# A change to a kernel

A Trainium2 kernel in raw Bass. Each change is traced through the code before it is run; then its result is given, and at the end why.

## The inputs

From the reference program:

~~~python
kernel_name = 'mk_prb_d1_jaxref_r8_0222c1'
~~~

The reference program's inputs, by name, type and shape:

~~~text
L0_attn_q_input: float32 [4, 512, 256]
L0_attn_Wq: float32 [256, 256]
L0_attn_bq: float32 [256]
L0_attn_Wk: float32 [16, 256]
L0_attn_bk: float32 [16]
L0_attn_Wv: float32 [16, 256]
L0_attn_bv: float32 [16]
L0_attn_Wo: float32 [256, 256]
L0_attn_bo: float32 [256]
L0_ffn_w_router: float32 [256, 32]
L0_ffn_corr_bias: float32 [32]
L0_ffn_gate_w: float32 [32, 256, 176]
L0_ffn_up_w: float32 [32, 256, 176]
L0_ffn_down_w: float32 [32, 176, 256]
L0_ffn_sh_gate_w: float32 [256, 352]
L0_ffn_sh_up_w: float32 [256, 352]
L0_ffn_sh_down_w: float32 [352, 256]
~~~

## The kernel

This version passes the check below. Parts that the changes do not touch are left out, as marked.

~~~python
from contextlib import ExitStack
import numpy as np
import concourse.bass as bass
from concourse import mybir
F32 = mybir.dt.float32
BF16 = mybir.dt.bfloat16
F16 = mybir.dt.float16
U32 = mybir.dt.uint32
I32 = mybir.dt.int32
ALU = mybir.AluOpType
ACT = mybir.ActivationFunctionType
AX = mybir.AxisListType.X
P = 128
B, T, D = 4, 512, 256
NTOK = B * T
# ... lines 16 to 24 stand in the diff
VRK = K0 + HD
LAST = 2
NPB = 3
# ... lines 28 to 35 stand in the diff
ROUNDS = NSLOT // RS
assert NSLOT % RS == 0
TOKEN = D + E
ROW = TOKEN + 4
HUGE = 3e38
BIG = 1e30
EPS = 1e-5
SCALE = 0.25
ST_GROUP = 4
NG = NH // ST_GROUP
NPX = 4
NXN = 8
NY = 6
# ... lines 49 to 53 left out
SH = ((0, P), (P, P), (2 * P, 2 * M - 2 * P))
DIES = ((18, 21), (21, 25), (25, 27), (27, 30), (30, 31), (31, 32))
NPAD = 4
EARLY_ROUTING, EARLY_CLEARS = 10, 18
CLEARED = (NSLOT + NPAD - 1) // NPAD
COPIED = 4
ZEROED = NTOK // (NPAD * P)
INITS = COPIED + SUB * 2 + 2 * (SUB - 1) * ZEROED + IT
NIX = 2
NCP = 2
# ... lines 64 to 66 left out
class Once:
    def __init__(self, eng):
        self.eng, self.top = eng, {}
    def wait_ge(self, sem, value):
        if value > self.top.get(id(sem), 0):
            self.top[id(sem)] = value
            self.eng.wait_ge(sem, value)
class Chain:
    def __init__(self, sem):
        self.sem, self.n = sem, 0
    def mark(self, ins):
        ins.then_inc(self.sem, 1)
        self.n += 1
        return self.n
class Plan:
    def __init__(self):
        self.steps, self.nth, self.kinds = [], {}, {}
        self.used, self.last_of = {}, [None] * 8
        self.count = [0] * 9
        self.before = {}
# ... lines 87 to 90 left out
    def bank(self, key, *banks, speaker=None):
        self.before[key] = [u for u in dict.fromkeys(self.last_of[k] for k in banks) if u]
        speaker = banks[0] if speaker is None else speaker
        self.count[speaker] += 1
        self.used[key] = (speaker, self.count[speaker])
        for k in banks:
            self.last_of[k] = self.used[key]
# ... lines 98 to 128 left out
def attend_steps(streams):
    out, late, due = [], None, []
    for b in range(B):
# ... lines 132 to 139 left out
        for g in range(NG):
            for j in range(IT):
# ... lines 142 to 148 left out
                if late is not None:
                    out.append(("PV", *late))
                    if late[2] == IT - 1:
                        due = [[("heads", *late[:2])], []]
                        if late[1] == NG - 1:
                            due += [[("attT", late[0], 0)], [("attT", late[0], 1)]]
                filler()
                late = (b, g, j)
            if b + 2 < B:
                out.append(("stack", b + 2, g))
        assert done == [len(s) for _, _, s in streams[b]], (b, done)
    return out + [("PV", *late)]
def slots_of(j, n):
    return range(RS * j + 2 * n, RS * j + 2 * n + 2) if 0 <= j < ROUNDS else ()
def pairs_of(j):
    return range(2 * j, 2 * j + 2) if 0 <= j < ROUNDS else ()
def make_plan():
    steps = [("stats", 0), ("stats", 1), ("norm", 0), ("rows_act", 0), ("stats", 2), ("norm", 1), ("rows_act", 1),
             ("stats", 3)]
    first = [(0, KC), (0, 0), (0, 1)]
    steps += [("proj1", *u) for u in first] + [("norm", 2), ("norm", 3), ("rows", 2), ("rows", 3), ("stats", 4), ("stats", 5)]
    steps += [("proj2", *u) for u in first] + [("gate", 0, 0), ("up", 0, 0), ("norm", 4), ("rows", 4), ("stats", 6)]
    steps += [("proj3", *u) for u in first] + [("stack", 0, 0), ("gate", 0, 1), ("up", 0, 1), ("norm", 5), ("rows", 5)]
    steps += [("stats", 7), ("norm", 6), ("rows", 6), ("norm", 7), ("rows", 7), ("gated", 0, 0), ("gated", 0, 1), ("masks",)]
# ... lines 173 to 187 left out
    streams = [
        [(0, 36, max_steps(1) + [("clamp", 1)]), (37, 38, [("mrows", 1)]), (39, 40, [("max_out", 1)]), (1, 42, routing[EARLY_ROUTING:]),
         (2, 36, merged(merged(clears[EARLY_CLEARS:], [("copy", n) for n in range(COPIED)]),
                        [("zero", n) for n in range(2 * ZEROED)]))],
        [(0, 36, max_steps(2) + [("clamp", 2)]), (37, 38, [("mrows", 2)]), (39, 40, [("max_out", 2)]), (14, 46, [("down", 0, i) for i in range(IT)]),
         (3, 48, sends[:third]), (8, 48, load_steps(0, DIES[0][0]))],
        [(0, 36, max_steps(3) + [("clamp", 3)]), (37, 38, [("mrows", 3)]), (39, 40, [("max_out", 3)]), (14, 40, [("down", 1, i) for i in range(IT)]),
         (0, 48, sends[third:2 * third]), (43, 44, load_steps(*DIES[0]))],
        [(14, 26, [("down", 2, i) for i in range(IT)]), (0, 28, sends[2 * third:]), (1, 2, load_steps(*DIES[1])),
         (14, 15, load_steps(*DIES[2])), (27, 28, load_steps(*DIES[3])), (35, 36, load_steps(*DIES[4])),
         (16, 17, [("spread",)]), (20, 21, [("experts",)]), (38, 39, [("first_rows",)]), (46, 47, load_steps(*DIES[5]))],
    ]
    steps += attend_steps(streams)
    steps += [("sa", 0), ("heads", B - 1, NG - 1), ("sa", 1), *[("sb", i) for i in range(RS)],
              ("attT", B - 1, 0), ("attT", B - 1, 1)]
    plan = Plan()
    scores = maxes = singles = firsts = 0
    for kind, *a in steps:
        plan.add(kind, *a)
        if kind == "norm":
            for t in (2 * a[0], 2 * a[0] + 1):
                plan.bank(("norm", t), t % (4 if t < 8 else 2))
        elif kind in ("proj1", "values", "gate", "up"):
            plan.bank(("proj" if kind == "proj1" else kind, *a), 4 + firsts % 4)
            firsts += 1
        elif kind == "maxu" and a[0] == 0:
            plan.bank(("maxu", *a), 2 * (maxes % 2), 2 * (maxes % 2) + 1)
            maxes += 1
        elif kind in ("sa", "sb"):
            plan.bank((kind, *a), 2 * (kind == "sb") + a[0] % 2)
        elif kind in ("maxu", "down", "attT", "totals", "ranks", "experts"):
            plan.bank((kind, *a), S_BANKS[singles % 2])
            singles += 1
        elif kind in ("mrows", "heads"):
            plan.bank((kind, *a), X_BANK)
        elif kind == "S":
            plan.bank(("S", *a), 2 * (scores % 2), 2 * (scores % 2) + 1)
            scores += 1
        elif kind == "PV" and a[2] == 0:
            plan.bank(("O", a[0], a[1]), O_BANK, speaker=HEADS_SUM)
    for j in range(ROUNDS + 1):
        for n in range(2):
# ... lines 230 to 236 stand in the diff
            plan.bank(("sc", p), 4 + p % 2)
    for n in range(IT // 2):
        plan.bank(("tail", n), n)
    return plan
def build(nc, x, first, proj, tables, shared, sdn, wts, out):
    plan = make_plan()
    nth, used, before = plan.nth, plan.used, plan.before
    with ExitStack() as ctx:
        def sb(name, shape, dt=F32):
            return ctx.enter_context(nc.sbuf_tensor(name, shape, dt))
        def sbv(name, shape, dt=F32):
            return sb(name, shape, dt)[tuple(slice(None) for _ in shape)]
        def sem(name):
            return ctx.enter_context(nc.semaphore(name))
        def sems(name, n):
            return [sem(f"{name}{i}") for i in range(n)]
        weights = sb("weights", [P, E * WCOL])
        top = [E * WCOL - 37288]
        def carve(shape, dt=F32, parts=P):
            n = int(np.prod(shape))
            words = (n * mybir.dt.size(dt) + 31) // 32 * 8
            v = weights[0:parts, top[0]:top[0] + words]
# ... lines 259 to 266 left out
        def parted(whole, shapes):
            at, views = 0, []
            for shape in shapes:
                n = int(np.prod(shape))
                v = whole[:, at:at + n]
                views.append(v.rearrange("p (a b) -> p a b", b=shape[-1]) if len(shape) > 1 else v)
                at += n
            assert at == whole.shape[1]
            return views
        xnT = sb("xnT", [P, KC, NTOK])
        attT = sb("attT", [P, KC, NTOK])
        first_sb = sb("first_sb", [P, P + 8 + SUB + 1 + E])
        id_sb, col_sb, sub_sb, part_sb, iota_sb = parted(first_sb, ((P,), (8,), (SUB,), (1,), (E,)))
        ecol = sbv("ecol", [P, SUB])
        shared_sb = sb("shared_sb", [P, D + KC * D + KC * 4 * M])
        bo_sb, wo_sb, sgu_sb = parted(shared_sb, ((D,), (KC, D), (KC, 4 * M)))
        last_hidden = sbv("last_hidden", [P, len(SH), T])
        first_k = sbv("first_k", [P, T], BF16)
# ... lines 285 to 288 left out
        v_sb = sbv("v_sb", [P, NT, 2 * HD])
# ... lines 290 to 293 left out
        erow = slot_rows[0:1, 0:SUB * P].bitcast(I32).rearrange("p (q s) -> p q s", q=SUB)
        eid = slot_rows[:, SUB * P:SUB * P + NSLOT]
# ... lines 296 to 305 left out
        pexp_first = [carve([2, T]) for _ in range(NPX)]
# ... lines 307 to 334 left out
        ecmp = carve([SUB, E])
        ntile_raw = carve([2, E])
        assert top[0] >= DIES[0][0] * WCOL
        dies = []
        def until(start, *key):
            dies.append((start, top[0], key))
# ... lines 341 to 344 left out
        until(start, "down", 1, IT - 1)
# ... lines 346 to 349 left out
        ks = [first_k, carve([T], BF16), carve([T], BF16)]
        xn = carve([NXN, D])
        until(start, "attT", 2, 1)
        start = top[0]
        hidden += [carve([len(SH), T]), last_hidden]
        until(start, "down", 2, IT - 1)
# ... lines 356 to 359 left out
        assert top[0] == E * WCOL
        early_rows = attT[:, 0, 0:2 * T].rearrange("p (a b) -> p a b", a=2)
        o_sb = [xn[:, 0:4, :].rearrange("p (a b) d -> p a (b d)", a=2)] * (B - 1) + [early_rows]
        att = [xn[:, 4:8, :]] * (B - 1) + [attT[:, 1, 0:2 * T].rearrange("p (a b) -> p a b", a=IT)]
        sgu_flat = sgu_sb.rearrange("p a b -> p (a b)")
        ores = [sgu_flat[:, i * D:(i + 1) * D] for i in range(NOB)]
        pexp_later = [xnT[:, :, i * T:(i + 1) * T] for i in range(NPX)]
        slot_at = [0]
        xflat = xnT[:, :, :].rearrange("p a b -> p (a b)")
        def slot_view(n):
            v = xflat[:, slot_at[0]:slot_at[0] + n]
            slot_at[0] += n
            return v
# ... lines 373 to 387 stand in the diff
        k_d = nc.dram_tensor("k_d", [B, 3, HD, T], BF16).ap()
        xg_d = nc.dram_tensor("xg_d", [CLEARED * NPAD * P, ROW], F32).ap()
        acc_d = [nc.dram_tensor(f"acc_d{i}", [SUB * FULL, D], F32).ap() for i in range(2)]
        x_v = x.rearrange("(t p) d -> p t d", p=P)
        filled, emptied = sems("filled", 8), sems("emptied", 9)
        x_in = sems("x_in", len(X_CUTS))
        first_in, proj_in, tables_in, shared_in, sdn_in = [
            sem(n) for n in ("first_in", "proj_in", "tables_in", "shared_in", "sdn_in")]
        row_out, qk_out, max_in = sems("row_out", 4), sems("qk_out", NPB), sems("max_in", 2)
        stacked = [sems(f"stacked{b}_", NG) for b in range(B)]
        comb_out, init_in, cleared = sem("comb_out"), sem("init_in"), sem("cleared")
# ... lines 399 to 405 stand in the diff
        stats_done, rstd_done, norm_done, values_done = sem("stats_done"), sem("rstd_done"), sem("norm_done"), sem("values_done")
        high_done, mid_done = sem("high_done"), sem("mid_done")
        rest_done = {"dve": sem("rest_dve"), "pool": sem("rest_pool")}
        low_done = {"dve": sem("low_dve"), "pool": sem("low_pool")}
        clamp_done, mpart_done, pv_done = sem("clamp_done"), sem("mpart_done"), sem("pv_done")
        pairs_ready, gtop_done, masked_ready, mtop_done, selb_ready, comb_ready = [
            sem(n) for n in ("pairs_ready", "gtop_done", "masked_ready", "mtop_done", "selb_ready", "comb_ready")]
        ntile_done, below_ready, below_done, ends_ready, offs_ready = [
            sem(n) for n in ("ntile_done", "below_ready", "below_done", "ends_ready", "offs_ready")]
        slot_experts_done, spread_ready, places_ready, places_done, tokens_ready = [
            sem(n) for n in ("slot_experts_done", "spread_ready", "places_ready", "places_done", "tokens_ready")]
        pad_ready, sigmoid_done, silu_done = [sem(n) for n in ("pad_ready", "sigmoid_done", "silu_done")]
        proj_units = [s[1:] for s in plan.steps if s[0] == "proj1"]
        score_units = [s[1:] for s in plan.steps if s[0] == "S"]
# ... lines 420 to 435 left out
        def piece(h):
            return slice(h * NT * D // PIECES, (h + 1) * NT * D // PIECES)
        def part_of(a, q):
            n = SUB * a + q
            return weights[:, n * NT * D:(n + 1) * NT * D]
        def tokens_of(rows, h, n=1):
            b, t = TAIL_ORDER[h // 2], h % 2 * IT // 2
            return rows[b * T:(b + 1) * T, :].rearrange("(p t) d -> p (t d)", t=IT)[:, t * D:(t + n * IT // 2) * D]
        def load_parts(eng, w, q):
            for a in (1, 0):
                last = max(i for i in range(NSLOT) if acc_of(i) == a)
                w.wait_ge(added[last % NY], 16 * (last // NY + 1))
                k, n = used["sd", NSLOT - 1]
# ... lines 449 to 452 left out
        def sync_program(eng):
# ... lines 454 to 456 left out
            def rows(g):
# ... lines 458 to 468 left out
            def stack(b, g):
                heads = slice(0, NH)
# ... lines 471 to 473 left out
                if b >= 2:
                    heads = slice(g * ST_GROUP, (g + 1) * ST_GROUP)
# ... lines 476 to 494 left out
            def load(n):
                if n == 0:
                    for i in range(NPB):
                        w.wait_ge(qk_out[i], 16 * len(proj_units) // NPB)
                    k, m = used["up", B - 1, len(SH) - 1]
# ... lines 500 to 504 left out
                    w.wait_ge(init_in, 16 * INITS)
                    w.wait_ge(cleared, 16 * CLEARED)
                for start, end, key in dies:
                    if start < (n + 1) * WCOL and end > n * WCOL:
                        k, m = used[key]
                        w.wait_ge(filled[k], m)
                cols = slice(n * WCOL, (n + 1) * WCOL)
                eng.dma_start(weights[:, cols], wts[:, cols]).then_inc(loaded, 16)
            def store(b, i):
                k, n = used["down", b, i]
# ... lines 515 to 517 left out
            def load_rows(j):
# ... lines 519 to 521 left out
                elif j == 1:
                    w.wait_ge(pv_done, B * NG * IT)
                else:
# ... lines 525 to 527 left out
                    w.wait_ge(weight_done, j - 1)
                eng.dma_start(xg[j % 2], xg_d[RS * j * P:RS * (j + 1) * P, :].rearrange("(s p) c -> p s c", p=P)
                              ).then_inc(gathered[j % 2], 16)
            for kind, *a in plan.steps:
                if kind == "rows":
                    rows(*a)
# ... lines 534 to 539 left out
                elif kind == "copy":
                    r = slice(a[0] * NTOK // COPIED, (a[0] + 1) * NTOK // COPIED)
                    eng.dma_start(acc_d[1][r, :], x[r, :]).then_inc(init_in, 16)
                    if a[0] < 2:
                        for q in range(SUB):
                            eng.dma_start(acc_d[a[0]][q * FULL + NTOK:(q + 1) * FULL, :],
                                          pad_sb[:, 0, 0:D]).then_inc(init_in, 16)
                    t = (B - 1) * IT + a[0]
                    w.wait_ge(shared_in, 16)
                    eng.dma_start(acc_d[0][t * P:(t + 1) * P, :], bo_sb).then_inc(init_in, 16)
                elif kind == "zero":
                    at = FULL + a[0] // 2 * NPAD * P
                    eng.dma_start(acc_d[a[0] % 2][at:at + NPAD * P, :].rearrange("(p i) c -> p i c", i=NPAD),
                                  pad_sb[:, :, 0:D]).then_inc(init_in, 16)
# ... lines 554 to 561 left out
                elif kind == "down":
                    store(*a)
                elif kind == "first_rows":
# ... lines 565 to 572 left out
        def scalar_program(eng):
# ... lines 574 to 576 left out
            load_const(first_sb[:, :], first, first_in)
            load_const(proj_sb, proj, proj_in)
            def turned_tokens(g):
                for t in (2 * g, 2 * g + 1):
                    k, n = used["norm", t]
                    w.wait_ge(filled[k], n)
                    eng.copy(xnT[:, :, t * P:(t + 1) * P],
                             bank[:, k, 0:D].rearrange("p (a b) -> p a b", a=KC)).then_inc(emptied[k], 1)
            def rows(g):
# ... lines 586 to 589 left out
            def split_high(b, c):
# ... lines 591 to 603 left out
                else:
# ... lines 605 to 608 left out
                    eng.copy(vr_sb[0:HD + E, b % 2, :], bank[0:HD + E, k, :]).then_inc(emptied[k], 1)
                w.wait_ge(emptied[k], n)
                w.wait_ge(qk_out[i], 16 * (u // NPB))
                eng.copy(parts_sb[r:r + m, i, 0, :], q3).then_inc(high_done, 1)
            def split_mid(b, c):
# ... lines 614 to 616 left out
                eng.copy(parts_sb[r:r + m, i, 1, :], q32[r:r + m, i, :]).then_inc(mid_done, 1)
            def logits(b):
# ... lines 619 to 622 left out
                eng.copy(scores[:, b * IT:(b + 1) * IT, :], vr[:, :, HD:HD + E]).then_inc(emptied[k], 1)
            def sigmoids():
                k, n = used["values", B - 1]
# ... lines 626 to 639 left out
            def head_rows(b, g):
                at = b * NG + g
                if at >= 2:
                    k2, n2 = used["heads", (at - 2) // NG, (at - 2) % NG]
                    w.wait_ge(filled[k2], n2)
                w.wait_ge(pv_done, nth["PV", b, g, IT - 1])
                eng.copy(o_sb[b][:, g % 2, :], bank[:, O_BANK, :]).then_inc(emptied[HEADS_SUM], 1)
            def turned_heads(b, half):
                k, n = used["attT", b, half]
                w.wait_ge(filled[k], n)
                eng.copy(attT[:, :, b * T + half * 2 * P:b * T + (half + 1) * 2 * P].rearrange("p c (i t) -> p i c t", t=P),
# ... lines 651 to 665 left out
            def pair_turned(p):
# ... lines 667 to 671 left out
                eng.copy(xgT[p % 2], bank[:, k, :].rearrange("p (s a b) -> p s a b", s=2, a=KC)).then_inc(emptied[k], 1)
            def slot_silu(i):
                k, n = used["sb", i]
                if i >= 2:
                    k2, n2 = used["sb", i - 2]
                    w.wait_ge(emptied[k2], n2)
                w.wait_ge(filled[k], n)
                eng.activation(sg[i % 2], bank[:, k, 0:M], ACT.Silu).then_inc(silu_done, 1)
# ... lines 680 to 696 stand in the diff
                    if a[0] == 0:
                        load_const(shared_sb[:, :], shared, shared_in)
                    elif a[0] == 1:
                        load_const(tables_sb, tables, tables_in)
                        load_const(sdn_sb[:, :, :], sdn, sdn_in)
                elif kind == "rows_act":
                    rows(*a)
                elif kind == "proj1":
# ... lines 705 to 707 left out
                elif kind == "masks":
                    w.wait_ge(tables_in, 16)
                    eng.copy(mask_sb, masks32).then_inc(mask_ready, 1)
# ... lines 711 to 720 left out
                elif kind == "attT":
# ... lines 722 to 725 left out
                    max_rows(*a)
                elif kind == "sa":
                    pair_turned(*a)
                elif kind == "sb":
                    slot_silu(*a)
            for j in range(ROUNDS + 1):
                for n in range(2):
                    for i in slots_of(j, n) if j else ():
# ... lines 734 to 739 stand in the diff
                    pair_turned_hidden(p)
            load_parts(eng, w, 1)
        def vector_program(eng):
            w, own = Once(eng), Chain(dve_step)
            for i in range(3):
                eng.memset(ks[i][96:128, :], 1.0).then_inc(dve_ready, 1)
            own.mark(eng.memset(pad_flat, 0.0))
            def constants_ready():
# ... lines 748 to 763 left out
            def normalize(g):
                for t in (2 * g, 2 * g + 1):
# ... lines 766 to 771 left out
                    eng.tensor_scalar(xn[:, t % NXN, :], xin[:, t, :], mv[:, t, 0:1], rstd[:, t:t + 1],
                                      ALU.subtract, ALU.mult).then_inc(norm_done, 1)
# ... lines 774 to 785 left out
            def values(b):
# ... lines 787 to 790 left out
                eng.tensor_tensor(v_sb[:, b * IT:(b + 1) * IT, 0:HD], vr[:, :, 0:HD],
# ... lines 792 to 802 left out
            def clamp(b):
                k, n = used[max_steps(b)[-1]]
                w.wait_ge(emptied[k], n)
                eng.tensor_scalar(mx[:, b % 2], mx[:, b % 2], -BIG / 10, -1.0, ALU.max, ALU.mult).then_inc(clamp_done, 1)
            def max_parts(b):
                k, n = used["mrows", b]
                i, rows = b % 2, NH * IT
                w.wait_ge(filled[k], n)
                eng.tensor_copy(mrow[0:rows, 0, :], bank[0:rows, k, 0:P]).then_inc(emptied[k], 1)
# ... lines 812 to 814 left out
                own.mark(eng.tensor_copy(mpart[0:rows, i, 0, :], mrow[0:rows, 0, :]))
                w.wait_ge(dve_step, own.n)
                own.mark(eng.tensor_tensor(mrow[0:rows, 1, :], mrow[0:rows, 0, :], mpart[0:rows, i, 0, :], ALU.subtract))
                w.wait_ge(dve_step, own.n)
                own.mark(eng.tensor_copy(mpart[0:rows, i, 1, :], mrow[0:rows, 1, :]))
                w.wait_ge(dve_step, own.n)
                eng.tensor_tensor(mpart[0:rows, i, 2, :], mrow[0:rows, 1, :], mpart[0:rows, i, 1, :],
                                  ALU.subtract).then_inc(mpart_done, 1)
            def heads(b, g):
# ... lines 824 to 830 left out
                if 0 < b < B - 1:
                    k2, n2 = used["attT", b - 1, 1]
                    w.wait_ge(filled[k2], n2)
                w.wait_ge(dve_step, own.n)
                eng.tensor_tensor(att[b][:, :, g * 64:g * 64 + 64].rearrange("p i (h c) -> p i h c", h=ST_GROUP),
                                  o4[:, :, :, 0:HD], lrec[:, s].unsqueeze(3).to_broadcast([P, IT, ST_GROUP, HD]),
                                  ALU.mult).then_inc(emptied[k], 1)
# ... lines 838 to 849 left out
            def ranks():
# ... lines 851 to 855 left out
                own.mark(eng.tensor_scalar(ntile_raw[:, 0], cnt, (SR - 1) / 2, 1.0 / SR, ALU.add, ALU.mult))
# ... lines 857 to 860 left out
            def slot_experts():
                w.wait_ge(ends_ready, 1)
                w.wait_ge(first_in, 16)
                for q in range(SUB):
# ... lines 865 to 867 left out
                own.mark(eng.tensor_reduce(ecol[:, 0:SUB], ecmp, AX, ALU.add))
                w.wait_ge(dve_step, own.n)
                eng.tensor_scalar(ecol[:, 0:SUB], ecol[:, 0:SUB], float(E - 1), None, ALU.min).then_inc(slot_experts_done, 1)
            def spread_experts():
                w.wait_ge(slot_experts_done, 1)
                eng.tensor_copy(spread.rearrange("p (q r) -> p q r", q=SUB),
                                ecol[:, 0:SUB].unsqueeze(2).to_broadcast([P, SUB, SR])).then_inc(spread_ready, 1)
            def expert_numbers():
                k, n = used["experts",]
                w.wait_ge(filled[k], n)
                eng.tensor_copy(erow, bank[0:1, k, 0:SUB * P].rearrange("p (q s) -> p q s", q=SUB))
                eng.tensor_copy(eid, bank[:, k, SUB * P:SUB * P + NSLOT]).then_inc(emptied[k], 1)
            def places(n):
                k6 = slice(0, TOPK)
# ... lines 882 to 889 left out
            def gated(b, c):
# ... lines 891 to 894 left out
                eng.tensor_tensor(hidden[b][0:m, c, :], sh_act[0:m, u % 2, :], bank[0:m, k2, :],
                                  ALU.mult).then_inc(emptied[k2], 1)
            def with_bias(b, i):
                k, n = used["down", b, i]
                t = b * IT + i
                w.wait_ge(stored[t % NOB], 16 * (t // NOB))
                w.wait_ge(shared_in, 16)
                w.wait_ge(filled[k], n)
                eng.tensor_tensor(ores[t % NOB], bank[:, k, 0:D], bo_sb, ALU.add).then_inc(emptied[k], 1)
            def slot_gated(i):
                k, n = used["sb", i]
                if i >= RS:
# ... lines 907 to 913 stand in the diff
                    w.wait_ge(added[i % NY], 16 * (i // NY + 1))
                eng.tensor_scalar(index[:, j % NIX, :], xg[j % 2][:, :, TOKEN].bitcast(U32), part_sb, None, ALU.add)
                own.mark(eng.tensor_tensor(weight[:, j % NIX, :, 0:E], iota_sb.unsqueeze(1).to_broadcast([P, RS, E]),
                                           eid[:, RS * j:RS * (j + 1)].unsqueeze(2).to_broadcast([P, RS, E]), ALU.is_equal))
                w.wait_ge(dve_step, own.n)
                own.mark(eng.tensor_tensor(weight[:, j % NIX, :, 0:E], weight[:, j % NIX, :, 0:E],
                                           xg[j % 2][:, :, D:TOKEN], ALU.mult))
                w.wait_ge(dve_step, own.n)
                eng.tensor_reduce(weight[:, j % NIX, :, E], weight[:, j % NIX, :, 0:E], AX, ALU.add).then_inc(weight_done, 1)
            second = {}
            def second_gate_up(i):
                if i == 0:
                    k2, n2 = used["experts",]
                    w.wait_ge(emptied[k2], n2)
                    k2, n2 = used["down", B - 2, IT - 1]
                    w.wait_ge(filled[k2], n2)
                    for t in range((B - 1) * IT):
                        w.wait_ge(stored[t % NOB], 16 * (t // NOB + 1))
                    w.wait_ge(loaded, 16 * E)
                second[i] = eng.value_load(erow[0:1, 1, i:i + 1]) & (E - 1)
                if i >= NCP:
                    k, n = used["sb", i - NCP]
                    w.wait_ge(filled[k], n)
                eng.tensor_copy(second_gu[i % NCP], weights[:, bass.ds(second[i] * WCOL, GU)].rearrange(
                    "p (a b) -> p a b", a=KC)).then_inc(second_gu_done, 1)
            def second_down(i):
                if i == 1:
                    k, n = used["attT", B - 1, 1]
                    w.wait_ge(filled[k], n)
# ... lines 943 to 949 stand in the diff
                    statistics(*a)
                elif kind == "norm":
                    normalize(*a)
                elif kind == "proj2" and sub_by[tuple(a)] == "dve":
                    split_rest(*a)
                elif kind == "proj3" and sub_by[tuple(a)] == "dve":
                    split_low(*a)
# ... lines 957 to 988 left out
                elif kind == "experts":
# ... lines 990 to 995 left out
                elif kind == "down":
# ... lines 997 to 1002 left out
            for j in range(ROUNDS + 1):
                for n in range(2):
                    for i in slots_of(j, n) if j else ():
# ... lines 1006 to 1008 left out
                    for i in slots_of(j - 1, 1) if n == 0 else ():
# ... lines 1010 to 1012 left out
                for i in slots_of(j, 0):
                    second_down(i)
            def add_parts(a, h):
                w.wait_ge(part_in[a * PIECES + h // (a + 1) * (a + 1)], 16 * SUB)
                return eng.tensor_tensor(part_of(a, 0)[:, piece(h)], part_of(a, 0)[:, piece(h)], part_of(a, 1)[:, piece(h)], ALU.add)
            for h in range(PIECES):
                own.mark(add_parts(1, h))
                if TAIL_ORDER[h // 2] == B - 1:
# ... lines 1021 to 1029 left out
        def gpsimd_program(eng):
            w, own = Once(eng), Chain(pool_step)
            eng.memset(half_neg, -0.5).then_inc(pool_ready, 1)
            for v, value in ((v_sb, 1.0), (sfc, HUGE), (masked, HUGE), (gsum, HUGE), (comb_flat, 0.0)):
                eng.memset(v, value).then_inc(pool_ready, 1)
            def deviations(g):
                ts = slice(2 * g, 2 * g + 2)
# ... lines 1037 to 1060 left out
            def group_mask():
# ... lines 1062 to 1064 left out
                own.mark(eng.tensor_scalar(gsel[:, :, 0:G], gsel[:, :, 0:G], -1.0, BIG, ALU.add, ALU.mult))
# ... lines 1066 to 1068 left out
            def combine():
# ... lines 1070 to 1073 left out
                eng.tensor_tensor(comb[:, :, 0:E], sel, scores, ALU.mult).then_inc(comb_ready, 1)
            def offsets():
                w.wait_ge(ntile_done, 1)
                eng.tensor_tensor(cmp_a, ltri_sb, ntile.unsqueeze(1).to_broadcast([P, E, E]), ALU.mult).then_inc(below_ready, 1)
                w.wait_ge(below_done, 1)
                eng.tensor_tensor(ends, offs, ntile, ALU.add).then_inc(ends_ready, 1)
                eng.tensor_scalar(offs, offs, float(SR), 1.0, ALU.mult, ALU.add).then_inc(offs_ready, 1)
            def places():
# ... lines 1082 to 1086 left out
                eng.tensor_tensor(pos, pos, sel, ALU.mult).then_inc(places_ready, 1)
# ... lines 1088 to 1097 left out
            for kind, *a in plan.steps:
                if kind == "stats":
                    if a[0] == 1:
                        deviations(0)
                        w.wait_ge(proj_in, 16)
                        eng.tensor_scalar(bq_sb, bq_sb, SCALE, None, ALU.mult).then_inc(bias_ready, 1)
# ... lines 1104 to 1123 left out
            def add(i):
                a, y = acc_of(i), i % NY
                k, n = used["sd", i]
                if i < 2:
                    w.wait_ge(init_in, 16 * INITS)
# ... lines 1129 to 1132 left out
                if j is not None:
                    w.wait_ge(added[j % NY], 16 * (j // NY + 1))
                w.wait_ge(emptied[k], n)
                eng.indirect_dma_start(
                    out=acc_d[a][:, :], out_offset=bass.IndirectOffsetOnAxis(ap=index[:, i // RS % NIX, i % RS:i % RS + 1], axis=0),
                    in_=ys[y], in_offset=None, compute_op=ALU.add).then_inc(added[y], 16)
            for i in range(NSLOT):
                add(i)
        def tensor_program(eng):
# ... lines 1142 to 1152 left out
            def project(b, c):
                k, n = used["proj", b, c]
                rows, r0 = (P, 0) if c < KC else (HD, K0)
# ... lines 1156 to 1176 left out
            def scores_by_row(b, i, h0, nh, pair):
                key = ("maxu", b, i, h0, nh, pair)
# ... lines 1179 to 1194 left out
            def turn_max(b):
# ... lines 1196 to 1199 left out
                eng.transpose(bank[0:NH * IT, k, 0:P], mx[:, b % 2].rearrange("p h i -> p (h i)"),
                              id_sb).then_inc(filled[k], 1)
            def scores_by_key(b, g, j, half):
# ... lines 1203 to 1209 left out
                for p in range(2):
                    for m in range(per):
                        h = g * ST_GROUP + heads[p * per + m]
                        eng.matmul(bank[:, k + p, m * wide:(m + 1) * wide], ks[b % 3][0:99, c0:c0 + P],
                                   qs[b % 2][0:99, h, c0:T], start=True, stop=True, skip_group_check=True)
                        ins = eng.matmul(bank[:, k + p, m * wide:m * wide + P], mask_sb[:, 0, :], mask_sb[:, 2, :],
                                         start=False, stop=True, skip_group_check=True)
                ins.then_inc(filled[k], 1)
            def weigh_values(b, g, j):
# ... lines 1219 to 1223 left out
                for h in range(ST_GROUP):
# ... lines 1225 to 1227 left out
                    at = heads.index(h)
                    w.wait_ge(emptied[k2], n2)
                    ins = eng.matmul(bank[32 * h:32 * h + 32, O_BANK, c0:T], v_sb[:, b * IT + j, :],
                                     pexp_of(b, px_of[b, g, j, half])[:, at // per, at % per * wide:(at % per + 1) * wide],
                                     start=(j == 0), stop=True, skip_group_check=True)
                ins.then_inc(pv_done, 1)
            def turn_heads(b, g):
# ... lines 1235 to 1239 left out
                for i in range(IT):
                    ins = eng.transpose(bank[:, k, i * P:(i + 1) * P], o_sb[b][:, g % 2, i * P:(i + 1) * P], id_sb)
                ins.then_inc(filled[k], 1)
            def turn_attention(b, half):
                k, n = used["attT", b, half]
                for k2, n2 in before["attT", b, half]:
# ... lines 1246 to 1248 left out
                for i in range(2 * half, 2 * half + 2):
                    for c in range(KC):
                        ins = eng.transpose(bank[:, k, ((i % 2) * KC + c) * P:((i % 2) * KC + c + 1) * P],
                                            att[b][:, i, c * P:(c + 1) * P], id_sb)
# ... lines 1253 to 1259 left out
            def ranks():
# ... lines 1261 to 1263 left out
                eng.matmul(bank[:, k, :], mask_sb[:, 3, :], selb2, start=True, stop=True, skip_group_check=True)
                for t in range(NT - 1):
                    m = NT - 1 - t
                    ins = eng.matmul(bank[:, k, (t + 1) * E:].rearrange("p (t e) -> p t e", e=E), mask_sb[:, 4, :],
                                     selb[:, t, :].unsqueeze(1).to_broadcast([P, m, E]), start=False, stop=True,
                                     skip_group_check=True)
                ins.then_inc(filled[k], 1)
            def expert_row():
                k, n = used["experts",]
                for k2, n2 in before["experts",]:
                    w.wait_ge(emptied[k2], n2)
                w.wait_ge(spread_ready, 1)
                for q in range(SUB):
                    eng.matmul(bank[0:1, k, q * P:(q + 1) * P], ecol[:, q:q + 1], id_sb, start=True, stop=True)
                eng.transpose(bank[:, k, SUB * P:(SUB + 1) * P], spread, id_sb).then_inc(filled[k], 1)
            def gate_up(half, b, c):
                at, m = SH[c]
                at += 2 * M if half == "up" else 0
# ... lines 1282 to 1285 left out
                for i in range(KC):
                    ins = eng.matmul(bank[0:m, k, :], sgu_sb[:, i, at:at + m], xnT[:, i, b * T:(b + 1) * T],
                                     start=(i == 0), stop=(i == KC - 1))
                ins.then_inc(filled[k], 1)
            def shared_rows(b, tokens, out_rows, first):
                for c, (_, m) in enumerate(SH):
                    k2, n2 = used["up", b, c]
                    w.wait_ge(emptied[k2], n2)
                    eng.matmul(out_rows, hidden[b][0:m, c, tokens], sdn_sb[0:m, c, :],
                               start=first and c == 0, stop=False, skip_group_check=True)
            def attended_rows(b, tokens, out_rows):
                k2, n2 = used["attT", b, 1]
                w.wait_ge(emptied[k2], n2)
                for c in range(KC):
                    ins = eng.matmul(out_rows, attT[:, c, b * T:(b + 1) * T][:, tokens], wo_sb[:, c, :],
                                     start=False, stop=(c == KC - 1), skip_group_check=True)
                return ins
            def down(b, i):
                k, n = used["down", b, i]
                for k2, n2 in before["down", b, i]:
                    w.wait_ge(emptied[k2], n2)
                w.wait_ge(sdn_in, 16)
                tokens = slice(i * P, (i + 1) * P)
                shared_rows(b, tokens, bank[:, k, 0:D], True)
                attended_rows(b, tokens, bank[:, k, 0:D]).then_inc(filled[k], 1)
            def last_down(n):
# ... lines 1312 to 1314 left out
                for i in range(2):
                    tokens = slice(2 * n + i, T, IT)
                    shared_rows(B - 1, tokens, bank[:, k, i * D:(i + 1) * D], i == 0)
                    ins = attended_rows(B - 1, tokens, bank[:, k, i * D:(i + 1) * D])
                ins.then_inc(filled[k], 1)
            def pair_turn(p):
# ... lines 1321 to 1325 left out
                for m in range(2):
                    for c in range(KC):
                        ins = eng.transpose(bank[:, k, (KC * m + c) * P:(KC * m + c + 1) * P],
                                            xg[j % 2][:, 2 * p % RS + m, c * P:(c + 1) * P], id_sb)
                ins.then_inc(filled[k], 1)
            expert = {}
            def slot_gate_up(i):
                k, n = used["sb", i]
                if i == 0:
                    k2, n2 = used["experts",]
                    w.wait_ge(emptied[k2], n2)
                    w.wait_ge(loaded, 16 * E)
                expert[i] = eng.value_load(erow[0:1, 0, i:i + 1]) & (E - 1)
# ... lines 1339 to 1342 left out
                w.wait_ge(second_gu_done, i + 1)
                rows = xgT[i // 2 % 2][:, i % 2]
                for c in range(KC):
                    eng.matmul(bank[0:SR, k, 0:2 * M], rows[:, c, 0:SR],
                               weights[:, bass.ds(expert[i] * WCOL + c * 2 * M, 2 * M)],
                               start=(c == 0), stop=(c == KC - 1), skip_group_check=True)
                    ins = eng.matmul(bank[SR:P, k, 0:2 * M], rows[:, c, SR:P], second_gu[i % NCP][:, c, :],
                                     start=(c == 0), stop=(c == KC - 1), skip_group_check=True)
                ins.then_inc(filled[k], 1)
            def pair_turn_hidden(p):
# ... lines 1353 to 1382 stand in the diff
                elif kind == "proj1":
                    project(*a)
                elif kind == "values":
                    turn_values(*a)
                elif kind == "maxu":
                    scores_by_row(*a)
                elif kind == "mrows":
# ... lines 1390 to 1396 left out
                elif kind == "attT":
# ... lines 1398 to 1402 left out
                elif kind == "experts":
# ... lines 1404 to 1406 left out
                elif kind == "down":
                    down(*a)
                elif kind == "sa":
                    pair_turn(*a)
                elif kind == "sb":
                    slot_gate_up(*a)
            for j in range(ROUNDS + 1):
# ... lines 1414 to 1421 stand in the diff
                    pair_turn_hidden(p)
            for n in range(IT // 2):
                last_down(n)
        block = ctx.enter_context(nc.Block())
        block.sync(sync_program)
        block.scalar(scalar_program)
        block.vector(vector_program)
        block.gpsimd(gpsimd_program)
        block.tensor(tensor_program)
def chunked(a, k):
    return np.ascontiguousarray(a.reshape(k, a.shape[0] // k, -1).transpose(1, 0, 2))
def side_by_side(*parts):
    return np.concatenate([p.reshape(P, -1) for p in parts], 1)
def constants():
    p = np.arange(P)
    ident = np.eye(P, dtype=np.float32)
    masks = np.ones((P, 5, P), np.float32)
    masks[:, 0] = np.eye(P)
    masks[:, 1] = np.where(p[None, :] < p[:, None], 0.0, -BIG)
    masks[:, 2] = masks[:, 1].T
    masks[:, 3] = p[:, None] < p[None, :]
    jc = np.broadcast_to(np.arange(NT, dtype=np.float32) * P, (P, E, NT))
    ltri = np.broadcast_to((np.arange(E)[None, :] < np.arange(E)[:, None]).astype(np.float32), (P, E, E))
    col = np.zeros((P, 8), np.float32)
    col[:, 0] = p
    col[:, 4:8] = NTOK + (4 * p[:, None] + np.arange(NPAD)) % P
    subs = SUB * p[:, None] + np.arange(SUB)
    part = p // SR * FULL
    iota = np.broadcast_to(np.arange(E), (P, E))
    col = side_by_side(col, subs, part, iota).astype(np.float32)
    return dict(ident=ident, masks=masks, jc=jc, ltri=ltri, col=col)
def kernel(**inputs):
    import concourse.bacc as bacc
    from concourse.bass_utils import run_bass_kernel_spmd
    a = {k.removeprefix("L0_").removeprefix("attn_").removeprefix("ffn_"): np.asarray(v) for k, v in inputs.items()}
# ... lines 1457 to 1464 stand in the diff
        x=a["q_input"].reshape(NTOK, D),
        first=side_by_side(c["ident"], c["col"]),
        proj=side_by_side(chunked(a["Wq"].reshape(NH, HD, D).transpose(1, 0, 2).reshape(D, D).T, KC),
                          chunked(np.concatenate([a["Wv"].T, a["w_router"],
                                                  np.zeros((D, K0 - HD - E), np.float32), a["Wk"].T], 1), KC),
                          a["bq"].reshape(NH, HD).T.reshape(KC, P).T,
                          np.tile(a["bk"], P // HD), rows(a["bv"]), rows(a["corr_bias"])),
        tables=side_by_side(c["jc"], c["ltri"], c["masks"]),
        shared=side_by_side(rows(a["bo"]), chunked(a["Wo"].T, KC),
                            chunked(np.concatenate([a["sh_gate_w"], a["sh_up_w"]], 1), KC)),
        sdn=chunked(np.concatenate([a["sh_down_w"], np.zeros((len(SH) * P - 2 * M, D), np.float32)], 0), len(SH)), wts=wts)
    arrays = {f"in_{k}": np.ascontiguousarray(v) for k, v in arrays.items()}
    nc = bacc.Bacc("TRN2", target_bir_lowering=False, num_devices=1, dynamic_dma_scratch_size=8192)
    args = [nc.dram_tensor(k, v.shape, mybir.dt.from_np(v.dtype), kind="ExternalInput").ap()
# ... lines 1479 to 1482 left out
    return r.results[0]["out_y"].reshape(B, T, D)
~~~

## The check

Each version is built for the chip and then run in the instruction-level simulator with its race detector on. The run must end, and the outputs must be finite and agree with the reference within bounds. A version can fail by a data race, a semaphore race, a deadlock, NaN or inf, wrong values, a read of memory that it has not written, or a refusal by the build. The simulator fills memory that was never written with NaN and refuses most reads of bytes that still belong to an earlier tile.

## Change 1, to the kernel above

~~~diff
--- before.py
+++ after.py
@@ -16,9 +16,11 @@
 NT = NTOK // P
 IT = T // P
 KC = D // P
+SUB = 2
+SR = P // SUB
 NH, HD = 16, 16
 E, M = 32, 176
-MC = M // 2
+MR = M - P
 G, GE = 8, 4
 TOPK = 6
 K0 = 64
@@ -28,8 +30,6 @@
 NOB = 5
 WCOL = KC * 2 * M + 2 * D
 GU = KC * 2 * M
-SUB = 2
-SR = P // SUB
 NSLOT = ((NTOK * TOPK) // SR + E - 1 + SUB - 1) // SUB
 FULL = NTOK + P
 RS = 4
@@ -230,7 +230,7 @@
             for i in slots_of(j, n) if j else ():
                 plan.bank(("sb", i), 2 + i % 2)
             for i in slots_of(j - 1, n):
-                plan.bank(("sd", i), 6 + i // 2 % 2)
+                plan.bank(("sd", i), 6 + i % 2)
         for p in pairs_of(j + 1):
             plan.bank(("sa", p), p % 2)
         for p in pairs_of(j):
@@ -373,15 +373,16 @@
         xg = [stage, slot_view(RS * ROW).rearrange("p (a b) -> p a b", a=RS)]
         xgT = [slot_view(2 * D).rearrange("p (s a b) -> p s a b", s=2, a=KC) for _ in range(2)]
         sg = [slot_view(M) for _ in range(2)]
-        hh = [slot_view(M) for _ in range(RS)]
-        hT = [v.rearrange("p (s a b) -> p s a b", s=2, a=2) for v in (slot_view(4 * P), v_sb.rearrange("p a b -> p (a b)"))]
+        hh = [slot_view(3 * P) for _ in range(RS // 2)]
+        hT = [v.rearrange("p (a b) -> p a b", a=3) for v in (slot_view(3 * P), v_sb.rearrange("p a b -> p (a b)")[:, 0:3 * P])]
         index = slot_view(NIX * RS).bitcast(U32).rearrange("p (a b) -> p a b", a=NIX)
         weight = slot_view(NIX * RS * (E + 1)).rearrange("p (a b c) -> p a b c", a=NIX, b=RS)
         assert slot_at[0] <= KC * NTOK
         rows_of_two = [(c, D * i) for c in range(KC) for i in range(IT)]
         ys = [attT[:, c, at:at + D] for c, at in rows_of_two[:NY]]
         second_gu = [attT[:, :, 2 * T:2 * T + 2 * M], sgu_flat[:, 0:GU].rearrange("p (a b) -> p a b", a=KC)]
-        second_dn = [sgu_flat[0:MC, GU:GU + 2 * D], attT[0:MC, 1, 2 * D:4 * D]]
+        first_rest = [v[i * SR:i * SR + MR, 0:D] for v in (bo_sb, first_k.bitcast(F32)) for i in range(2)]
+        second_dn = [sgu_flat[:, GU:GU + 2 * D], attT[:, 1, 2 * D:4 * D]]
         bank = ctx.enter_context(nc.psum_tensor("bank", [P, 8, 512], F32))
         rows_d = nc.dram_tensor("rows_d", [NTOK, ROW], F32).ap()
         q_d = nc.dram_tensor("q_d", [B, 3, D, T], BF16).ap()
@@ -399,7 +400,8 @@
         loaded, stored, gathered, added = sem("loaded"), sems("stored", NOB), sems("gathered", 2), sems("added", NY)
         part_in = sems("part_in", 2 * PIECES)
         fetched, sent = sems("fetched", NST), sems("sent", NST)
-        second_gu_done, second_dn_done, weight_done = sem("second_gu_done"), sem("second_dn_done"), sem("weight_done")
+        second_gu_done, second_dn_done, first_done, weight_done = [
+            sem(n) for n in ("second_gu_done", "second_dn_done", "first_done", "weight_done")]
         merged_done, out_done = sem("merged_done"), sem("out_done")
         dve_step, act_step, pool_step = sem("dve_step"), sem("act_step"), sem("pool_step")
         pool_ready, dve_ready, mask_ready, bias_ready = sem("pool_ready"), sem("dve_ready"), sem("mask_ready"), sem("bias_ready")
@@ -680,17 +682,33 @@
             def pair_turned_hidden(p):
                 k, n = used["sc", p]
                 if p >= 2:
-                    k2, n2 = used["sd", 2 * (p - 2) + 1]
-                    w.wait_ge(filled[k2], n2)
-                w.wait_ge(filled[k], n)
-                eng.copy(hT[p % 2][0:MC], bank[0:MC, k, :].rearrange("p (s a b) -> p s a b", s=2, a=2)).then_inc(emptied[k], 1)
+                    for i in (2 * p - 4, 2 * p - 3):
+                        k2, n2 = used["sd", i]
+                        w.wait_ge(filled[k2], n2)
+                w.wait_ge(filled[k], n)
+                eng.copy(hT[p % 2], bank[:, k, 0:3 * P].rearrange("p (a b) -> p a b", a=3)).then_inc(emptied[k], 1)
             def slot_scaled(i):
                 k, n = used["sd", i]
                 w.wait_ge(added[i % NY], 16 * (i // NY))
                 w.wait_ge(weight_done, i // RS + 1)
-                w.wait_ge(filled[k], used["sd", i | 1][1])
-                eng.activation(ys[i % NY], bank[:, k, i % 2 * D:(i % 2 + 1) * D], ACT.Copy,
+                w.wait_ge(filled[k], n)
+                eng.activation(ys[i % NY], bank[:, k, 0:D], ACT.Copy,
                                scale=weight[:, i // RS % NIX, i % RS, E:]).then_inc(emptied[k], 1)
+            def first_rows(i):
+                if i == 0:
+                    k, n = used["attT", B - 1, 1]
+                    w.wait_ge(emptied[k], n)
+                    for key in (("experts",), ("down", B - 2, IT - 1)):
+                        k, n = used[key]
+                        w.wait_ge(emptied[k], n)
+                    w.wait_ge(init_in, 16 * INITS)
+                    w.wait_ge(loaded, 16 * E)
+                if i >= RS:
+                    k, n = used["sd", i - RS]
+                    w.wait_ge(filled[k], n)
+                first = eng.value_load(erow[0:1, 0, i:i + 1]) & (E - 1)
+                rows = slice(i % 2 * SR, i % 2 * SR + MR)
+                eng.copy(first_rest[i % RS], weights[rows, bass.ds(first * WCOL + GU + D, D)]).then_inc(first_done, 1)
             for kind, *a in plan.steps:
                 if kind == "norm":
                     turned_tokens(*a)
@@ -734,6 +752,8 @@
                         slot_silu(i)
                     for i in slots_of(j - 1, n):
                         slot_scaled(i)
+                    for i in slots_of(j, n):
+                        first_rows(i)
                 for p in pairs_of(j + 1):
                     pair_turned(p)
                 for p in pairs_of(j):
@@ -907,7 +927,10 @@
                     k2, n2 = used["sc", (i - RS) // 2]
                     w.wait_ge(filled[k2], n2)
                 w.wait_ge(silu_done, i + 1)
-                eng.tensor_tensor(hh[i % RS], sg[i % 2], bank[:, k, M:2 * M], ALU.mult).then_inc(emptied[k], 1)
+                tile, s = hh[i // 2 % 2], i % 2
+                eng.tensor_tensor(tile[:, s * P:(s + 1) * P], sg[s][:, 0:P], bank[:, k, M:M + P], ALU.mult)
+                eng.tensor_tensor(tile[:, 2 * P + s * SR:2 * P + s * SR + MR], sg[s][:, P:M], bank[:, k, M + P:2 * M],
+                                  ALU.mult).then_inc(emptied[k], 1)
             def round_weights(j):
                 w.wait_ge(gathered[j % 2], 16 * (j // 2 + 1))
                 for i in range(RS * (j - NIX), RS * (j - NIX + 1)) if j >= NIX else ():
@@ -943,7 +966,7 @@
                 if i >= NCP:
                     k, n = used["sd", i - NCP]
                     w.wait_ge(filled[k], n)
-                eng.tensor_copy(second_dn[i % NCP], weights[0:MC, bass.ds(second[i] * WCOL + GU, 2 * D)]
+                eng.tensor_copy(second_dn[i % NCP], weights[:, bass.ds(second[i] * WCOL + GU, 2 * D)]
                                 ).then_inc(second_dn_done, 1)
             for kind, *a in plan.steps:
                 if kind == "stats":
@@ -1353,30 +1376,33 @@
                 k, n = used["sc", p]
                 for k2, n2 in before["sc", p]:
                     w.wait_ge(emptied[k2], n2)
-                for m in range(2):
-                    i = 2 * p + m
+                for i in (2 * p, 2 * p + 1):
                     k2, n2 = used["sb", i]
                     w.wait_ge(emptied[k2], n2)
-                    for c in range(2):
-                        ins = eng.transpose(bank[0:MC, k, (2 * m + c) * P:(2 * m + c + 1) * P],
-                                            hh[i % RS][:, c * MC:(c + 1) * MC], id_sb)
+                for c in range(3):
+                    ins = eng.transpose(bank[:, k, c * P:(c + 1) * P], hh[p % 2][:, c * P:(c + 1) * P], id_sb)
                 ins.then_inc(filled[k], 1)
-            def slot_down(i):
-                k, n = used["sd", i]
-                if i % 2 == 0:
+            def pair_down(p):
+                k, n = used["sc", p]
+                w.wait_ge(emptied[k], n)
+                turned = hT[p % 2]
+                for i in (2 * p, 2 * p + 1):
+                    k, n = used["sd", i]
                     for k2, n2 in before["sd", i]:
                         w.wait_ge(emptied[k2], n2)
-                k2, n2 = used["sc", i // 2]
-                w.wait_ge(emptied[k2], n2)
-                w.wait_ge(second_dn_done, i + 1)
-                rows, at = hT[i // 2 % 2][0:MC, i % 2], i % 2 * D
-                for c in range(2):
-                    eng.matmul(bank[0:SR, k, at:at + D], rows[:, c, 0:SR],
-                               weights[0:MC, bass.ds(expert[i] * WCOL + GU + c * D, D)],
-                               start=(c == 0), stop=(c == 1), skip_group_check=True)
-                    ins = eng.matmul(bank[SR:P, k, at:at + D], rows[:, c, SR:P], second_dn[i % NCP][:, c * D:(c + 1) * D],
-                                     start=(c == 0), stop=(c == 1), skip_group_check=True)
-                ins.then_inc(filled[k], 1)
+                    w.wait_ge(second_dn_done, i + 1)
+                    eng.matmul(bank[0:SR, k, 0:D], turned[:, i % 2, 0:SR], weights[:, bass.ds(expert[i] * WCOL + GU, D)],
+                               start=True, stop=False, skip_group_check=True)
+                    eng.matmul(bank[SR:P, k, 0:D], turned[:, i % 2, SR:P], second_dn[i % NCP][:, 0:D],
+                               start=True, stop=False, skip_group_check=True)
+                w.wait_ge(first_done, 2 * p + 2)
+                for i in (2 * p, 2 * p + 1):
+                    k, n = used["sd", i]
+                    rest = slice(i % 2 * SR, i % 2 * SR + MR)
+                    eng.matmul(bank[0:SR, k, 0:D], turned[rest, 2, 0:SR], first_rest[i % RS],
+                               start=False, stop=True, skip_group_check=True)
+                    eng.matmul(bank[SR:P, k, 0:D], turned[rest, 2, SR:P], second_dn[i % NCP][rest, D:2 * D],
+                               start=False, stop=True, skip_group_check=True).then_inc(filled[k], 1)
             for kind, *a in plan.steps:
                 if kind == "norm":
                     turn_tokens(*a)
@@ -1414,8 +1440,8 @@
                 for n in range(2):
                     for i in slots_of(j, n) if j else ():
                         slot_gate_up(i)
-                    for i in slots_of(j - 1, n):
-                        slot_down(i)
+                    if j:
+                        pair_down(2 * j - 2 + n)
                 for p in pairs_of(j + 1):
                     pair_turn(p)
                 for p in pairs_of(j):
@@ -1457,8 +1483,10 @@
     def rows(v):
         return np.broadcast_to(v, (P, v.shape[0]))
     gu = np.stack([a["gate_w"], a["up_w"]], 2).reshape(E, KC, P, 2 * M).transpose(2, 0, 1, 3).reshape(P, E, GU)
-    dn = a["down_w"].reshape(E, 2, MC, D).transpose(2, 0, 1, 3).reshape(MC, E, 2 * D)
-    dn = np.concatenate([dn, np.zeros((P - MC, E, 2 * D), dn.dtype)], 0)
+    dn = np.zeros((P, E, 2 * D), gu.dtype)
+    dn[:, :, 0:D] = a["down_w"][:, 0:P].transpose(1, 0, 2)
+    for r in range(0, P, SR):
+        dn[r:r + MR, :, D:] = a["down_w"][:, P:].transpose(1, 0, 2)
     wts = np.concatenate([gu, dn], 2).reshape(P, E * WCOL)
     c = constants()
     arrays = dict(
~~~

### Trace

1. Hunks in order.
 - Constants: `SUB`, `SR` move up; `MC` becomes `MR = M - P` = 48.
 - Plan: `sd` i moves from bank `6 + i // 2 % 2` to `6 + i % 2`.
 - Buffers: `hh` becomes two [P,384] tiles, `hT` becomes [P,3,128], `first_rest` is new over `bo_sb` and `first_k`, `second_dn` covers all partitions.
 - Semaphore: `first_done` is new.
 - ACT: `pair_turned_hidden` copies 384 columns, `slot_scaled` reads columns 0:D, and `first_rows` is a new copy.
 - DVE: `slot_gated` has two multiplies, and `second_down` copies all rows.
 - PE: `pair_turn_hidden` does three transposes, and `pair_down` replaces `slot_down`.
 - Host: `dn` has a new layout.

2. Constants. `NSLOT` = (192+31+1)//2 = 112, `ROUNDS` = 28, pairs 0..55. `SUB` and `SR` need only `P`. No printed line still names `MC`. The local `first` and `rows` inside ACT's `first_rows` shadow outer names only inside that function.

3. Space in `xflat` (4096 columns). 1168 (xg) + 1024 (xgT) = 2192; + 352 (sg) = 2544; + 768 (hh) = 3312; + 384 (hT) = 3696; + 8 (index) = 3704; + 264 (weight) = 3968. The assert holds. Did a moved view land in a different `pexp_later` buffer with another last reader? `index` and `weight` now cover columns 3696..3967, token offsets 1648..1919, buffer 3; they were at 1712..1983, also buffer 3. `hh` and `hT` are first written behind PE's `sb` and `sc` fills, which follow the last PV in `steps`; the Trainium skill says matmuls complete in program order. Closed.

4. `hT[1]` takes `v_sb` flat columns 0:384 of 16*32 = 512. Its first write is ACT's pair 1 copy, behind `filled` of `sc` 1, after all PVs. Fine.

5. Does the third transpose read unwritten bytes? `slot_gated` writes columns 0:128, 128:256, 256:304 and 320:368. Columns 304:320 and 368:384 are never written under the name `hh`. The bytes are `xnT`: tile 0 gaps at flat 2848..2863 and 2912..2927, tile 1 gaps at 3232..3247 and 3296..3311. `turned_tokens` wrote every `xnT` column for all 16 token tiles (`eng.copy(xnT[:, :, t * P:(t + 1) * P]`), and exponentials may have followed. They are initialised, finite, and consumed by PE long before. A transpose sends a stale column to its own output partition: rows 48:64 and 112:128 of chunk 2. The matmuls read only `rest`, 0:48 or 64:112. No leak.

6. `slot_gated` ordering. The first multiply has no increment; the second raises `emptied[k]`. VectorE's queue is strict FIFO per the Trainium skill, and the two writes are disjoint, so nothing passes between them. PE waits for both slots' `emptied` before the transposes. Reuse: slot 4 waits `filled` of `sc` (4-4)//2 = 0, the last reader of `hh[0]`; slot 111 (p 55) waits `sc` 53. `sg[s]` is freed by the second multiply's increment, which is the last reader. Closed.

7. `pair_turned_hidden`. Bank 4+p%2 columns 0:384 are all written by three 128x128 transposes, so the copy of 128 rows is defined. `hT` reuse at p=2 waits `filled` for `sd` 0 and 1; at p=55, for 106 and 107. These are the last readers of that tile.

8. PSUM counts. `sd` i now lives alone in bank 6+i%2 and advances that bank's count by one. PE raises `filled[k]` once per slot, ACT raises `emptied[k]` once per slot, and `slot_scaled` waits `n` itself. Slots 2p and 2p+1 wait `before`, meaning slots 2p-2 and 2p-1, or the attention phase's last user of the bank at p=0. Pool's `add` uses the same `used` entry. Consistent.

9. Accumulation. For slot 2p, `start=True` with output partitions 0:64 clears quadrants 0 and 1 of bank 6, then 64:128 clears quadrants 2 and 3. Slot 2p+1 does this in bank 7. The 48-row matmuls then add with `start=False`. Does interleaving two open groups clear a partial sum? They are in different banks; the zero region is one bank by written quadrants. No.

10. Row-tile collision. The 48-row matmuls start at partition 0 for even slots and 64 for odd slots, so they may run concurrently. The Trainium skill warns that different row tiles writing one bank at once collide. Even goes to bank 6, odd to bank 7, so they never share. The two halves of one slot are different column tiles in the same row tile, which is allowed. The earlier 128-row matmul uses all row groups, including those of the following short one. ACT reading bank 6 after slot 2p's `filled` meets PE in bank 7 only.

11. Operand partitions. `first_rest[i % 4]`: 0 is bo rows 0:48, 1 is bo 64:112, 2 is first_k 0:48, 3 is first_k 64:112. The parity matches `rest` in `turned` and in `second_dn`. `first_k` is 512 bf16 = 256 fp32 words, exactly D. The bitcast widens the element on a contiguous, full row; how the builder handles this is not printed.

12. Who still uses `bo_sb` and `first_k` when `first_rows(0)` writes? `bo_sb` readers: `with_bias` up to `("down", 2, 3)`, whose `emptied` is waited (earlier ones precede it on DVE's FIFO), and the DMAs to `acc_d[0]`, covered by `init_in` at 16*INITS. `first_k` is `ks[0]`, read by batch 0 and 3 scores; the last precede `attT` (3,1) on PE, whose ACT copy is waited. DVE's memset of rows 96:128 preceded those scores. Closed.

13. `first_rows` reads. `erow` is behind `emptied` of `experts`, and `weights` behind `loaded` 16*32. The buffer for i=4 waits `filled` of `sd` 0, raised after the matmul that reads `first_rest[0]`. The tail's `load_parts` overwrites `weights`; it waits for the final adds and also for `filled` of `sd` 111, a fill which itself needs `first_done` 112. Ordered.

14. Deadlock. ACT at j=0 issues copies 0..3. PE at j=1, n=0 needs `first_done` 2 and `second_dn_done` 2; `second_down` 0 and 1 run at the end of DVE's j=0. ACT at j=1 does silu 4, 5, scales 0, 1 and then copies 4, 5, waiting on `sd` 0, 1, already filled. Middle j=10, n=1: PE `pair_down(19)` needs `first_done` 40, finished in ACT's round 9. `second_down` 38, 39 wait `sd` 36, 37, pair 18. Last, j=28, n=1: pair 55 needs 112, all issued in round 27. The bodies of DVE lines 1010-1012 are left out, but the pairwise fill adds only a dependence on the other slot of the pair, whose wait looks one pair back.

15. `second_dn` now spans all partitions. `sgu_flat` 704:1216 of 1408 overlaps `ores` 2..4 as columns, and `stored` waits cover every partition. `attT[:, 1, 512:1024]` overlaps `att[3]`; `second_down(1)` waits `filled` of `attT` (3,1). `ys` stops at column 512 there.

16. Host. `dn[:, :, 0:D]` carries hidden rows 0..127 and `D:` carries rows 128..175 at partitions 0 and 64; 704+512 = 1216 = `WCOL`. PE pairs chunk 0/1 with the first D columns and chunk 2 with `GU + D`. The gated product is split at 128 in the same way. The sum covers all 176 hidden values once.

17. Weighing: no fault was found. The riskiest new access is ACT's overwrite of `bo_sb` and `first_k`, closed by the waits on `("down", B - 2, IT - 1)`, `init_in` and `attT` in `first_rows`. Residual doubt lies in the widening bitcast and the left-out lines. The forecast is that the version passes.

Verdict before the run: it passes the check (chance of passing: 87 in 100).

### Result

The version passed the check.

## Why change 1 passed

A near version failed with a data race:

~~~text
RaceCondition: Single-core race (core 0)
WRITE(attT) without proper synchronization with prior op WRITE(attT) which is DVE instruction #435, but this WRITE is only synchronized with DVE instructions through #423.
Prior Instruction I-4257 : DVE TensorCopy out=[dt.float32@attT_set+2560:[[4096, 128], [1, 512]]] in=[dt.float32@weights_set:R[DVE_tmp_4262][[38912, 128], [1, 512]]]  update:S[second_dn_done]++1
Current Instruction I-1003 : ACT TensorCopy out=[dt.float32@attT_set+2560:[[4096, 48], [1, 256]]] in=[dt.float32@weights_set:R[Activation_tmp_1012][[38912, 48], [1, 256]]]  update:S[first_done]++1
~~~

From that version to this one:

~~~diff
--- before.py
+++ after.py
@@ -382,5 +382,5 @@
         ys = [attT[:, c, at:at + D] for c, at in rows_of_two[:NY]]
         second_gu = [attT[:, :, 2 * T:2 * T + 2 * M], sgu_flat[:, 0:GU].rearrange("p (a b) -> p a b", a=KC)]
-        first_rest = [attT[i % 2 * SR:i % 2 * SR + MR, c, at:at + D] for c, at in rows_of_two[NY:] for i in range(2)]
+        first_rest = [v[i * SR:i * SR + MR, 0:D] for v in (bo_sb, first_k.bitcast(F32)) for i in range(2)]
         second_dn = [sgu_flat[:, GU:GU + 2 * D], attT[:, 1, 2 * D:4 * D]]
         bank = ctx.enter_context(nc.psum_tensor("bank", [P, 8, 512], F32))
@@ -699,6 +699,8 @@
                     k, n = used["attT", B - 1, 1]
                     w.wait_ge(emptied[k], n)
-                    k, n = used["experts",]
-                    w.wait_ge(emptied[k], n)
+                    for key in (("experts",), ("down", B - 2, IT - 1)):
+                        k, n = used[key]
+                        w.wait_ge(emptied[k], n)
+                    w.wait_ge(init_in, 16 * INITS)
                     w.wait_ge(loaded, 16 * E)
                 if i >= RS:
~~~

The easiest place to break was the home of `first_rest`, the ACT-written copy of the first experts' last 48 hidden rows. `rows_of_two[NY:]` leaves channel 1 at columns 512 and 768. `second_dn[1]` is `attT[:, 1, 2 * D:4 * D]`, the same columns 512:1024.

In the near version those places held `first_rest`. The message shows it: DVE I-4257 writes 512 columns at attT+2560 (2048 + 512) on 128 partitions and raises `second_dn_done`. ACT I-1003 writes 256 columns there on 48 partitions and raises `first_done`. ACT was synchronized with DVE only through #423, while the write was #435. A wait alone would have let one engine destroy the other's live rows; that variant was not run.

The passing line puts `first_rest` in `bo_sb` and `first_k.bitcast(F32)`, storage separate from `second_dn`. The new home needs its old readers finished: the `("down", B - 2, IT - 1)` wait covers `with_bias`, `init_in` at `16 * INITS` covers the DMAs out of `bo_sb`, and the `attT` wait covers the last scores reading `first_k`. Reuse after four slots waits for `filled` of `used["sd", i - RS]`.

The deciding rule comes from code and message: two live buffers on two engines need disjoint bytes.

The trace in hindsight. The forecast was right. Steps 11 to 13 decided it: they place `first_rest`, list its old readers and check its reuse, while step 15 places `second_dn[1]` and `ys`. The trace never set those ranges against each other in words, though they are disjoint as it lists them. The recounts hold: 3968 columns, pair 19 needing `first_done` 40, pair 55 needing 112. The result settles the widening bitcast that step 11 left open for the build. Step 14 leaned on left-out DVE lines, step 6 on VectorE completing its two multiplies in order, and step 10 on how a short matmul follows a full one; the pass settles these for the simulator, not for a chip.

To carry over. When a change gives one engine a new scratch view carved from old buffers, compare its columns and partitions with every other engine's live views of that tensor, then find a wait for each earlier reader.
